# A change to a kernel

A Trainium2 kernel in Tile. Each change is traced through the code before it is run; then its result is given, and at the end why.

## The inputs

The reference program's inputs, by name, type and shape:

~~~text
x: float32 [3125, 256]
src: int32 [53125]
dst: int32 [53125]
edge_type_16: int32 [53125]
edge_weight: float32 [53125]
L0_gnn_thetas: float32 [3, 256, 256]
L0_gnn_phis: float32 [3, 256, 256]
L0_gnn_gammas: float32 [3, 256]
L0_gnn_betas: float32 [3, 256]
L1_gnn_basis1: float32 [8, 256, 256]
L1_gnn_att1: float32 [16, 8]
L1_gnn_root1: float32 [256, 256]
L1_gnn_bias1: float32 [256]
L1_gnn_ln1_g: float32 [256]
L1_gnn_ln1_b: float32 [256]
L1_gnn_basis2: float32 [8, 256, 256]
L1_gnn_att2: float32 [16, 8]
L1_gnn_root2: float32 [256, 256]
L1_gnn_bias2: float32 [256]
L1_gnn_ln2_g: float32 [256]
L1_gnn_ln2_b: float32 [256]
L2_gnn_W: float32 [256, 256]
L2_gnn_b: float32 [256]
L3_gnn_Wqkv: float32 [256, 768]
L3_gnn_bqkv: float32 [768]
L3_gnn_ln_attn_g: float32 [256]
L3_gnn_ln_attn_b: float32 [256]
L3_gnn_ln_res_g: float32 [256]
L3_gnn_ln_res_b: float32 [256]
L3_gnn_W_in: float32 [256, 1024]
L3_gnn_b_in: float32 [1024]
L3_gnn_W_out: float32 [1024, 256]
L3_gnn_b_out: float32 [256]
~~~

## The kernel

This version passes the check below. Parts that the changes do not touch are left out, as marked.

~~~python
from contextlib import ExitStack
import numpy as np
import concourse.bass as bass
import concourse.tile as tile
from concourse import mybir
from concourse._compat import with_exitstack
F32 = mybir.dt.float32
BF = mybir.dt.bfloat16
I32 = mybir.dt.int32
AF = mybir.ActivationFunctionType
OP = mybir.AluOpType
AX = mybir.AxisListType
PSUM = bass.MemoryType.PSUM
DRAM = bass.MemoryType.DRAM
N = 3125
# ... lines 16 to 28 stand in the diff
    win = []
    for c in range(nch):
        n0 = 128 * c // kp
        n1 = min((128 * c + 127) // kp, nr - 1)
        win.append((n0, n1))
    return win
WIN = [windows(KP[j], NRS[j]) for j in range(T)]
NCH = [len(w) for w in WIN]
WID = [max(b - a + 1 for a, b in w) for w in WIN]
CO = [sum(NCH[:j]) for j in range(T)]
SC = sum(NCH)
MOFF, _o = {}, 0
for _j in range(T):
    if (KP[_j], NRS[_j]) not in MOFF:
        MOFF[(KP[_j], NRS[_j])] = _o
        _o += NCH[_j] * WID[_j]
MTOT = _o
def emask_np():
    m = np.zeros((128, MTOT), np.float32)
    for j in range(T):
        kp, o, w = KP[j], MOFF[(KP[j], NRS[j])], WID[j]
        for c, (n0, n1) in enumerate(WIN[j]):
            for e in range(128):
                n = (128 * c + e) // kp
                if n <= n1:
                    m[e, o + c * w + n - n0] = 1.0
# ... lines 55 to 61 stand in the diff
    if parts is not None:
        p = [p[0], parts]
    return bass.AP(tensor=a.tensor, offset=a.offset + off, ap=[p] + [list(f) for f in free])
class Kern:
    def __init__(self, tc, ins, out, stop=None):
        self.tc, self.nc, self.i, self.out, self.stop = tc, tc.nc, ins, out, stop
        self.done = False
    def gather(self, out, table, idx, axis=0):
        self.nc.gpsimd.indirect_dma_start(
            out=out, out_offset=None, in_=table,
            in_offset=bass.IndirectOffsetOnAxis(ap=idx, axis=axis))
    def run(self):
        with ExitStack() as ctx:
            self.top(ctx)
    def top(self, ctx):
        tc, nc = self.tc, self.nc
        self.cst = ctx.enter_context(tc.tile_pool(name="cst", bufs=1))
        self.dr = ctx.enter_context(tc.tile_pool(name="dr", bufs=1, space=DRAM))
        self.constants()
        self.pos = self.cst.tile([128, S], I32, name="pos_nm")
        self.mask = self.cst.tile([128, S], F32, name="mask_nm")
        self.nperm = self.cst.tile([128, T], I32, name="nperm")
        self.nf = self.cst.tile([128, T], F32, name="nf")
        self.key = self.cst.tile([128, T], F32, name="keyp")
        self.flg = self.cst.tile([128, 2 * T + 5], F32, name="flg")
# ... lines 87 to 104 stand in the diff
                    self.pre(c2)
                ep = c0.enter_context(tc.tile_pool(name="em", bufs=1, side="right"))
                self.coef = ep.tile([128, SC, 16], F32, name="coef")
                self.emi = ep.tile([128, SC], I32, name="emi")
                with ExitStack() as c2:
                    self.L0(c2)
                if self.done:
                    self.xpc.close()
                    return
            with ExitStack() as c1:
                self.L1(c1)
            if self.done:
                self.xpc.close()
                return
        with ExitStack() as c1:
            self.L23(c1)
        self.xpc.close()
        if self.done:
            return
        bad = self.cst.tile([1, 1], I32, name="bad")
        with tc.tile_pool(name="fin", bufs=1) as fp, tc.tile_pool(name="finp", bufs=1, space=PSUM) as fpp:
            fs = fp.tile([128, 1], F32, name="fs")
            nc.vector.tensor_reduce(fs, self.flg, AX.X, OP.add)
            ps = fpp.tile([1, 1], F32, name="fps")
            nc.tensor.matmul(ps, fs, self.ones[:, 0:1], start=True, stop=True)
            nc.vector.tensor_scalar(bad, ps, 0.0, None, OP.is_gt)
        rv = nc.values_load(bad[0:1, 0:1], min_val=0, max_val=1)
        with tc.If(rv > 0):
            with ExitStack() as c1:
                self.slow(c1)
    def dump(self, tiles, key):
        if self.stop != key:
            return False
        for j in range(T):
            nr = NRS[j]
# ... lines 140 to 142 left out
    def scatter(self, src, j):
        nr = NRS[j]
# ... lines 145 to 147 left out
    def constants(self):
        nc, cst = self.nc, self.cst
        it = cst.tile([128, 128], I32, name="it_pf")
        nc.gpsimd.iota(it, pattern=[[1, 128]], base=0, channel_multiplier=-1)
        self.ident = cst.tile([128, 128], F32, name="ident")
        nc.vector.tensor_scalar(self.ident, it, 0.0, None, OP.is_equal)
        self.uincl = cst.tile([128, 128], F32, name="uincl")
        nc.vector.tensor_scalar(self.uincl, it, 0.0, None, OP.is_ge)
        self.ustr = cst.tile([128, 128], F32, name="ustr")
        nc.vector.tensor_scalar(self.ustr, it, 0.0, None, OP.is_gt)
        self.ltstr = cst.tile([64, 64], F32, name="ltstr")
        nc.vector.tensor_scalar(self.ltstr, it[:64, :64], 0.0, None, OP.is_lt)
        self.sh64 = cst.tile([64, 128], F32, name="sh64")
        nc.vector.tensor_scalar(self.sh64, it[:64, :], 64.0, None, OP.is_equal)
        self.ones = cst.tile([128, 128], F32, name="ones")
        nc.vector.memset(self.ones, 1.0)
        self.ioc = cst.tile([128, 128], F32, name="ioc")
        nc.gpsimd.iota(self.ioc, pattern=[[1, 128]], base=0, channel_multiplier=0,
                       allow_small_or_imprecise_dtypes=True)
        self.iocb = cst.tile([128, 128], BF, name="iocb")
        nc.vector.tensor_copy(self.iocb, self.ioc)
        self.iop = cst.tile([128, 1], F32, name="iop")
        nc.gpsimd.iota(self.iop, pattern=[[0, 1]], base=0, channel_multiplier=1,
                       allow_small_or_imprecise_dtypes=True)
        self.kcb = cst.tile([128, T], F32, name="kcb")
        for j in range(T):
            nc.vector.memset(self.kcb[:, j:j + 1], float((PADF - KS[j] - 1) * 3))
        self.real = cst.tile([128, T], F32, name="real")
        nc.vector.memset(self.real, 1.0)
        nc.vector.tensor_scalar(self.real[:, T - 1:T], self.iop, 53.0, None, OP.is_lt)
    def wL0(self, ctx):
# ... lines 179 to 186 left out
        with tc.tile_pool(name="w0l", bufs=2) as lp, tc.tile_pool(name="w0p", bufs=2, space=PSUM) as pp:
            for l in range(3):
                th = lp.tile([128, 2, 256], F32, name="th")
                ph = lp.tile([128, 2, 256], F32, name="ph")
                nc.scalar.dma_start(th, self.i["L0_gnn_thetas"][l].rearrange("(o p) f -> p o f", p=128))
                nc.scalar.dma_start(ph, self.i["L0_gnn_phis"][l].rearrange("(o p) f -> p o f", p=128))
                nc.vector.tensor_tensor(ph, ph, th, OP.subtract)
                for s, w in enumerate((th, ph)):
                    ps = pp.tile([128, 2, 256], F32, name="wps")
                    for o in range(2):
                        for k in range(2):
                            nc.tensor.transpose(ps[:, k, o * 128:(o + 1) * 128], w[:, o, k * 128:(k + 1) * 128], self.ident)
                    nc.scalar.copy(self.w0[l][:, :, s * 256:(s + 1) * 256], ps)
    def pre(self, ctx):
        nc, tc = self.nc, self.tc
        p = ctx.enter_context(tc.tile_pool(name="pre", bufs=1))
        pp = ctx.enter_context(tc.tile_pool(name="prep", bufs=2, space=PSUM))
        p2 = ctx.enter_context(tc.tile_pool(name="prep2", bufs=2, space=PSUM))
        dsti = p.tile([EP, EC + 1], I32, name="dsti")
        nc.vector.memset(dsti[:, EC:EC + 1], -1)
        nc.sync.dma_start(dsti[:, :EC], self.i["dst"].rearrange("(p c) -> p c", p=EP))
        raw = p.tile([EP, 3, EC], I32, name="raw")
        nc.sync.dma_start(raw[:, 0, :], self.i["src"].rearrange("(p c) -> p c", p=EP))
        nc.sync.dma_start(raw[:, 1, :], self.i["edge_type_16"].rearrange("(p c) -> p c", p=EP))
# ... lines 211 to 217 stand in the diff
        nc.vector.tensor_scalar(lo_i, dsti, 63, None, OP.bitwise_and)
        nc.vector.tensor_copy(lob, lo_i)
        nc.vector.tensor_scalar(lo_i, dsti, 6, None, OP.arith_shift_right)
        nc.vector.tensor_copy(hib, lo_i)
        hctx = ExitStack()
        hp = hctx.enter_context(tc.tile_pool(name="hist", bufs=1))
        ohl = hp.tile([EP, 64, EC + 1], BF, name="ohl")
        ohh = hp.tile([EP, 49, EC + 1], BF, name="ohh")
        for v in range(64):
            nc.vector.tensor_scalar(ohl[:, v, :], lob, float(v), None, OP.is_equal)
        for v in range(49):
            nc.vector.tensor_scalar(ohh[:, v, :], hib, float(v), None, OP.is_equal)
        tabi = p.tile([EP, EC, 3], F32, name="tabi")
        nc.scalar.copy(tabi[:, :, 0], raw[:, 0, :])
        nc.scalar.copy(tabi[:, :, 1], raw[:, 1, :])
        nc.scalar.copy(tabi[:, :, 2], raw[:, 2, :].bitcast(F32))
        zt = p.tile([1, PADF * 3], F32, name="zt")
        nc.vector.memset(zt, -1.0)
        nc.sync.dma_start(self.etab[0:PADF * 3].rearrange("(a b) -> a b", a=1), zt)
        nc.sync.dma_start(self.etab[(PADF + E) * 3:].rearrange("(a b) -> a b", a=1), zt)
# ... lines 238 to 244 stand in the diff
            nc.scalar.copy(xTo[:, :, c * 128:c * 128 + nr], tp[:, :, :nr])
        cps = pp.tile([64, 49], F32, name="cps", tag="sm")
        for c in range(EC):
            nc.tensor.matmul(cps, ohl[:, :, c], ohh[:, :, c], start=(c == 0), stop=(c == EC - 1))
        c64 = p.tile([64, 49], F32, name="c64")
        nc.vector.tensor_copy(c64, cps)
        hctx.close()
# ... lines 252 to 258 stand in the diff
            nc.scalar.copy(pt[:nr, c, :256], pq[:nr])
        cp = pp.tile([128, T], F32, name="cp", tag="sm")
        nc.tensor.matmul(cp, self.ident[:64, :], bc(c64, [[2, 25]]), start=True, stop=False)
        nc.tensor.matmul(cp[:, :24], self.sh64, bc(c64, [[2, 24]], off=1), start=False, stop=True)
        cnt = p.tile([128, T], F32, name="cnt")
        nc.vector.tensor_copy(cnt, cp)
        cum = p.tile([128, T], F32, name="cum")
        nc.vector.memset(cum[:, 0:1], 0.0)
        for h in range(1, T):
            nc.vector.tensor_tensor(cum[:, h:h + 1], cum[:, h - 1:h], cnt[:, h - 1:h], OP.add)
        ep = pp.tile([128, T], F32, name="ep", tag="sm")
        nc.tensor.matmul(ep, self.uincl, cnt, start=True, stop=False)
        nc.tensor.matmul(ep, self.ones, cum, start=False, stop=True)
        epi = p.tile([128, T], I32, name="epi")
        nc.vector.tensor_copy(epi, ep)
        pay = p.tile([128, T, 5], BF, name="pay")
        e0 = p.tile([128, T], I32, name="e0")
        nc.vector.tensor_scalar(e0, epi, 255, None, OP.bitwise_and)
        nc.vector.tensor_copy(pay[:, :, 0], e0)
        nc.vector.tensor_scalar(e0, epi, 8, None, OP.arith_shift_right)
        nc.vector.tensor_copy(pay[:, :, 1], e0)
        nc.vector.tensor_copy(pay[:, :, 3], bc(self.iop, [[0, T]]))
        nc.vector.tensor_copy(pay[:, :, 4], self.ioc[:, :T])
        kb = p.tile([128, T], F32, name="kb")
        nc.vector.tensor_scalar(kb, cnt, 63.0, 1.0, OP.min, OP.max)
        nc.vector.tensor_tensor(kb, kb, self.real, OP.mult)
        nc.vector.tensor_copy(pay[:, :, 2], kb)
        oh = pl.tile([128, T, 64], BF, name="ohk")
        nc.vector.tensor_tensor(oh, bc(pay, [[5, T], [0, 64]], off=2), bc(self.iocb, [[0, T], [1, 64]]), OP.is_equal)
        ce = p.tile([128, T + 1, 64], BF, name="ce")
        nc.vector.memset(ce[:, 0], 0.0)
        for h in range(T):
            nc.vector.tensor_tensor(ce[:, h + 1], ce[:, h], oh[:, h], OP.add)
        rr = p.tile([128, 64], F32, name="rr")
        nc.vector.tensor_copy(rr, ce[:, T])
        tk = pp.tile([64, 1], F32, name="tk", tag="sm")
        nc.tensor.matmul(tk, rr, self.ones[:, 0:1], start=True, stop=True)
        tb = p.tile([64, 128], F32, name="tb")
        nc.vector.tensor_copy(tb, bc(tk, [[0, 128]]))
        bp = pp.tile([128, 64], F32, name="bp", tag="sm")
        nc.tensor.matmul(bp, self.ustr, rr, start=True, stop=False)
        nc.tensor.matmul(bp, tb, self.ltstr, start=False, stop=True)
        b_s = p.tile([128, 64], F32, name="b_s")
        nc.vector.tensor_copy(b_s, bp)
        w = p.tile([128, T, 64], F32, name="w")
        nc.vector.tensor_tensor(w, ce[:, :T], bc(b_s, [[0, T], [1, 64]]), OP.add)
# ... lines 305 to 313 stand in the diff
        nc.vector.tensor_scalar(pli, posi, 127, None, OP.bitwise_and)
        nc.vector.tensor_copy(plo, pli)
        phi_ = p.tile([128, T], I32, name="phi")
        nc.vector.tensor_scalar(phi_, posi, 7, None, OP.arith_shift_right)
        nc.vector.tensor_copy(phb, phi_)
        ohj = p.tile([128, T, T], BF, name="ohj")
        nc.vector.tensor_tensor(ohj, bc(phb, [[1, T], [0, T]]), bc(self.iocb, [[0, T], [1, T]]), OP.is_equal)
        mvp = p.tile([128, T, 5, T], BF, name="mvp")
        nc.vector.tensor_tensor(mvp, bc(ohj, [[T, T], [0, 5], [1, T]]), bc(pay, [[5, T], [1, 5], [0, T]]), OP.mult)
        ohr = p.tile([128, T, 128], BF, name="ohr")
        ip = pp.tile([128, 5, T], F32, name="ip", tag="sm")
        for c in range(T):
            nc.vector.tensor_scalar(ohr[:, c], self.iocb, plo[:, c:c + 1], None, OP.is_equal)
            nc.tensor.matmul(ip, ohr[:, c], mvp[:, c], start=(c == 0), stop=(c == T - 1))
        ip_s = p.tile([128, 5, T], F32, name="ip_s")
        nc.vector.tensor_copy(ip_s, ip)
        ef = p.tile([128, T], F32, name="ef")
        nc.vector.scalar_tensor_tensor(ef, ip_s[:, 1], 256.0, ip_s[:, 0], OP.mult, OP.add)
        nc.vector.scalar_tensor_tensor(self.idxb, ef, 3.0, self.kcb, OP.mult, OP.add)
        nc.vector.scalar_tensor_tensor(self.nf, ip_s[:, 4], 128.0, ip_s[:, 3], OP.mult, OP.add)
        nc.vector.tensor_copy(self.nperm, self.nf)
        nc.vector.tensor_copy(self.key, ip_s[:, 2])
        t0 = self.tabs[0]
        nc.sync.dma_start(t0[:1536].rearrange("(c p) d -> p c d", p=128), pt[:, :12])
        nc.scalar.dma_start(t0[1536:3072].rearrange("(c p) d -> p c d", p=128), pt[:, 12:24])
        nc.scalar.dma_start(t0[3072:3125], pt[:53, 24])
    def spawn(self, gen):
        self.pend.append(gen)
    def tick(self, n=1, pend=None):
        pend = self.pend if pend is None else pend
        for _ in range(n):
            for g in list(pend):
# ... lines 346 to 352 left out
    def L0(self, ctx):
# ... lines 354 to 356 left out
        wk = ctx.enter_context(tc.tile_pool(name="l0w", bufs=2))
# ... lines 358 to 361 left out
        ep = ctx.enter_context(tc.tile_pool(name="emp", bufs=2))
# ... lines 363 to 370 left out
        def checks():
# ... lines 372 to 375 left out
            with tc.tile_pool(name="chk", bufs=1) as cp:
                sd = cp.tile([EP, 3, EC], I32, name="c_sd")
                nc.sync.dma_start(sd[:, 0], self.i["src"].rearrange("(p c) -> p c", p=EP))
                nc.sync.dma_start(sd[:, 1], self.i["dst"].rearrange("(p c) -> p c", p=EP))
                nc.vector.memset(sd[:, 2], N)
# ... lines 381 to 385 left out
                a = cp.tile([EP, 2, EC], I32, name="c_a")
                q = cp.tile([EP, 2, EC], I32, name="c_q")
                g = cp.tile([EP, 2, EC], I32, name="c_g")
# ... lines 389 to 391 left out
                ri = cp.tile([EP, 2, 4], I32, name="c_ri")
# ... lines 393 to 414 left out
        def fetch(j):
            K, nr = KS[j], NRS[j]
            blk = bp.tile([128, KS[0] + 1, 3], F32, name="blk")
# ... lines 418 to 420 left out
            self.gather(blk[:nr, :K + 1].rearrange("p a b -> p (a b)"), view, self.idxb[:nr, j:j + 1], axis=1)
            m = self.mask[:nr, SO[j]:SO[j] + K]
            nc.vector.tensor_scalar(m, self.ioc[:nr, :K], self.key[:nr, j:j + 1], float(K + 1), OP.add, OP.is_ge)
            d = bp.tile([128, KS[0]], F32, name="dsel")
            sel = bp.tile([128, KS[0]], I32, name="sel")
# ... lines 426 to 428 left out
        def fetch2(j):
            K, nr, blk = KS[j], NRS[j], blks[j]
# ... lines 431 to 439 left out
        def fetch_x(j):
            nr = NRS[j]
            self.gather(self.xp[j][:nr], self.i["x"], self.nperm[:nr, j:j + 1])
# ... lines 443 to 445 left out
            for k in range(2):
                nc.tensor.transpose(tp[:, k, :nr], self.xp[j][:nr, k * 128:(k + 1) * 128], self.ident[:nr, :nr])
            yield
            nc.scalar.copy(self.xT[:, :, j * 128:j * 128 + nr], tp[:, :, :nr])
        def emprep(j):
            kp, nch, nr = KP[j], NCH[j], NRS[j]
# ... lines 452 to 459 left out
            nc.vector.tensor_copy(self.emi[:, CO[j]:CO[j] + nch], ps[:, :nch])
            for c0 in range(0, nch, 8):
                g = min(8, nch - c0)
                et = ep.tile([16, 1024], F32, name="et16")
                ew = ep.tile([16, 1024], F32, name="ew16")
                nc.sync.dma_start(et[:, :g * 128], fl[1, c0 * 128:(c0 + g) * 128].partition_broadcast(16))
                nc.sync.dma_start(ew[:, :g * 128], fl[2, c0 * 128:(c0 + g) * 128].partition_broadcast(16))
                yield
                nc.vector.scalar_tensor_tensor(et[:, :g * 128], et[:, :g * 128], self.iop[:16], ew[:, :g * 128], OP.is_equal, OP.mult)
                q0 = (-(c0 * 128) + kp - 1) % kp
# ... lines 470 to 476 left out
                nc.scalar.copy(self.coef[:, CO[j] + c0:CO[j] + c0 + g].rearrange("p c b -> p (c b)"), ps[:, :g * 16])
        def epil(l, j, acc, stat):
            K, nr = KS[j], NRS[j]
            pq = pq_.tile([128, 512], F32, name="pq")
            for k in range(2):
                nc.tensor.matmul(pq[:nr], self.xT[:, k, j * 128:j * 128 + nr], self.w0[l][:, k, :], start=(k == 0), stop=(k == 1))
# ... lines 483 to 491 left out
            nc.scalar.activation(self.xT[:, :, j * 128:j * 128 + nr], tp[:, :, :nr], AF.Relu)
            yield
            for k in range(2):
                nc.vector.bn_stats(stat[:, k, j], self.xT[:, k, j * 128:j * 128 + nr])
        def x1gen(j):
            nr = NRS[j]
            tp = tp_.tile([128, 2, 128], F32, name="tp")
            for k in range(2):
                nc.tensor.transpose(tp[:nr, k, :], self.xT[:, k, j * 128:j * 128 + nr], self.ident)
            yield
            u = wk.tile([128, 256], F32, name="ptl", bufs=4)
            nc.vector.tensor_tensor(u[:nr], tp[:nr].rearrange("p a b -> p (a b)"), self.xp[j][:nr], OP.add)
            yield from self.ln(wk, u[:nr], self.xp[j][:nr], nr)
            nc.sync.dma_start(self.x1t[j * 128:j * 128 + nr], self.xp[j][:nr])
            yield
            yield from self.tr(tp_, self.xp[j], self.xT[:, :, j * 128:j * 128 + nr], nr)
        for l in range(3):
            stat = st.tile([128, 2, T, 6], F32, name=f"stat{l}")
            rl = 257 if l == 0 else 256
            if l == 0:
                fetch(0)
                fetch(1)
            for j in range(T):
                K, nr = KS[j], NRS[j]
                if l == 0:
                    if j + 2 < T:
                        fetch(j + 2)
                    self.spawn(fetch_x(j))
                    fetch2(j)
                if l == 1:
                    self.spawn(emprep(j))
                acc = wk.tile([128, 4, 256], F32, name="acc", bufs=3)
                prev = None
                for ci, k0 in enumerate(range(0, K, 4)):
                    g = min(4, K - k0)
# ... lines 527 to 533 stand in the diff
                        prev = t
                    elif ci == 1:
                        nc.vector.tensor_tensor(acc[:nr, :g], prev[:nr, :g, :256], t[:nr, :g, :256], OP.max)
                        if g < 4:
                            nc.vector.tensor_copy(acc[:nr, g:], prev[:nr, g:, :256])
                    else:
                        nc.vector.tensor_tensor(acc[:nr, :g], acc[:nr, :g], t[:nr, :g, :256], OP.max)
                    self.tick()
                if l == 0:
                    nc.vector.tensor_copy(self.pos[:nr, SO[j]:SO[j] + K], fls[j][:nr, 0, :K])
                    nc.sync.dma_start(self.fl[j].rearrange("d (p k) -> p d k", p=128), fls[j][:, :, :K + 1])
                    if j == 3:
                        checks()
                self.spawn(epil(l, j, acc, stat))
            self.drain()
            mv = st.tile([128, 2, 2], F32, name=f"mv{l}")
            for k in range(2):
                nc.vector.bn_aggr(mv[:, k], stat[:, k].rearrange("p a b -> p (a b)"))
            sc = st.tile([128, 2, 2], F32, name=f"sc{l}")
            ve = st.tile([128, 2], F32, name=f"ve{l}")
            nc.vector.tensor_scalar(ve, mv[:, :, 1], EPS, None, OP.add)
            nc.scalar.activation(ve, ve, AF.Sqrt)
            nc.vector.reciprocal(ve, ve)
# ... lines 557 to 564 stand in the diff
                    nr = NRS[j]
                    if l < 2:
                        pq = pp_.tile([128, 256], F32, name="pp")
                        for k in range(2):
                            nc.tensor.matmul(pq[:nr], self.xT[:, k, j * 128:j * 128 + nr], self.w0[l + 1][:, k, :256], start=(k == 0), stop=(k == 1))
                        ptl = wk.tile([128, 256], F32, name="ptl", bufs=4)
                        nc.vector.tensor_copy(ptl[:nr], pq[:nr])
                        nc.sync.dma_start(self.tabs[l + 1][j * 128:j * 128 + nr], ptl[:nr])
                    else:
                        self.spawn(x1gen(j))
                        self.tick()
            self.drain()
        self.dump(self.xp, "x1")
    def ln(self, pool, u, out, nr):
        nc = self.nc
        st = pool.tile([128, 6], F32, name="ln_st", bufs=4)
        mv = pool.tile([128, 2], F32, name="ln_mv", bufs=4)
        rs = pool.tile([128, 1], F32, name="ln_rs", bufs=4)
        nc.vector.bn_stats(st[:nr], u)
        nc.vector.bn_aggr(mv[:nr], st[:nr])
        nc.vector.tensor_scalar(rs[:nr], mv[:nr, 1:2], EPS, None, OP.add)
        nc.scalar.activation(rs[:nr], rs[:nr], AF.Sqrt)
        yield
        nc.vector.reciprocal(rs[:nr], rs[:nr])
        nc.vector.tensor_scalar(out, u, mv[:nr, 0:1], rs[:nr], OP.subtract, OP.mult)
    def tr(self, psp, src, dst, nr, name="tp"):
# ... lines 591 to 603 left out
    def L1(self, ctx):
# ... lines 605 to 627 left out
        self.dinv = self.cst.tile([128, T], F32, name="dinv")
# ... lines 629 to 632 left out
        wk = ctx.enter_context(tc.tile_pool(name="l1k", bufs=2))
# ... lines 634 to 636 left out
        def epil(li, j, zt, zs, halves):
            nr = NRS[j]
# ... lines 639 to 641 left out
            for h in range(2):
                nc.tensor.matmul(y2[:nr], self.xT[:, h, j * 128:j * 128 + nr], root[li][:, h], start=(h == 0), stop=False)
# ... lines 644 to 659 left out
            if li == 0:
                hh = wk.tile([128, 256], F32, name="hh")
                nc.scalar.activation(hh[:nr], t[:nr], AF.Relu)
                nc.sync.dma_start(self.h1t[j * 128:j * 128 + nr], hh[:nr])
                yield
                yield from self.tr(yp_, hh, self.xT[:, :, j * 128:j * 128 + nr], nr)
            else:
                nc.vector.scalar_tensor_tensor(u[:nr], t[:nr], 0.0, self.xp[j][:nr], OP.max, OP.add)
                yield from self.ln(wk, u[:nr], self.xp[j][:nr], nr)
                yield
                xt = wk.tile([128, 2, 128], F32, name="xt")
                yield from self.tr(yp_, self.xp[j], xt[:, :, :nr], nr)
                yw = yp_.tile([128, 256], F32, name="yw")
                for h in range(2):
                    nc.tensor.matmul(yw[:nr], xt[:, h, :nr], w2[:, h], start=(h == 0), stop=(h == 1))
                yield
                hh = wk.tile([128, 256], F32, name="hh")
                nc.scalar.activation(hh[:nr], yw[:nr], AF.Copy, scale=self.dinv[:nr, j:j + 1])
                nc.sync.dma_start(self.yt[j * 128:j * 128 + nr], hh[:nr])
        for li in range(2):
            table = (self.x1t, self.h1t)[li]
            for j in range(T):
                K, kp, nr, nch, wd = KS[j], KP[j], NRS[j], NCH[j], WID[j]
                mv = wk.tile([128, mvw], F32, name="mv")
                o = MOFF[(kp, nr)]
                nc.vector.tensor_tensor(
                    mv[:, :nch * wd * 8].rearrange("p (c w b) -> p c w b", c=nch, w=wd),
                    bc(em, [[wd, nch], [1, wd], [0, 8]], off=o),
                    bc(self.coef, [[16, nch], [0, wd], [1, 8]], off=CO[j] * 16 + li * 8), OP.mult)
                halves = [(0, min(nr, 64))] + ([(64, nr)] if nr > 64 else [])
                zt = [zp_.tile([128, 2, 512], F32, name="z") for _ in halves]
                first = [True, True]
                zs = wk.tile([128, 2, 8, 128], F32, name="zs")
# ... lines 693 to 699 stand in the diff
                        if s0 >= s1:
                            continue
                        for h in range(2):
                            off = (c * wd + s0 - n0) * 8
                            nc.tensor.matmul(zt[q][:, h, (s0 - a) * 8:(s1 - a) * 8], g[:, h * 128:(h + 1) * 128],
                                             mv[:, off:off + (s1 - s0) * 8],
                                             start=first[q], stop=True, skip_group_check=True)
                        first[q] = False
                    if done == 0 and len(halves) == 2 and n1 >= 64 and (c + 1 == nch or WIN[j][c + 1][0] >= 64):
                        self.evac(zs, zt, halves, 0)
                        done = 1
                    if c % 2 == 1 or kp < 16:
                        self.tick()
                self.spawn(epil(li, j, zt, zs, halves))
            self.drain()
        self.dump(self.xp, "x2")
    def evac(self, zs, zt, halves, q):
        a, b = halves[q]
        for h in range(2):
            self.nc.scalar.copy(zs[:, h, :, a:b], bc(zt[q], [[1, 8], [8, b - a]], off=h * 512))
    def L23(self, ctx):
        nc, tc = self.nc, self.tc
        wp = ctx.enter_context(tc.tile_pool(name="l3w", bufs=1))
        b2 = self.bcl(wp, "b2", self.i["L2_gnn_b"])
# ... lines 724 to 742 left out
        with tc.tile_pool(name="l3wp", bufs=1, space=PSUM) as pp:
# ... lines 744 to 759 left out
        with ExitStack() as c1:
            gp = c1.enter_context(tc.tile_pool(name="l2g", bufs=10))
            wk = c1.enter_context(tc.tile_pool(name="l2k", bufs=3))
            pp = c1.enter_context(tc.tile_pool(name="l2p", bufs=2, space=PSUM))
            def epil2(j, acc):
                nr = NRS[j]
                u = wk.tile([128, 256], F32, name="u")
                nc.vector.scalar_tensor_tensor(u[:nr], acc[:nr], self.dinv[:nr, j:j + 1], b2[:nr], OP.mult, OP.add)
                nc.vector.scalar_tensor_tensor(u[:nr], u[:nr], 0.0, self.xp[j][:nr], OP.max, OP.add)
                yield from self.ln(wk, u[:nr], self.xp[j][:nr], nr)
                h = wk.tile([128, 256], F32, name="h")
                yield from self.ln(wk, self.xp[j][:nr], h[:nr], nr)
                yield
                ht = wk.tile([128, 2, 128], F32, name="ht")
                yield from self.tr(pp, h, ht[:, :, :nr], nr)
                qp = pp.tile([128, 768], F32, name="qp")
                for a, b in ((0, 512), (512, 768)):
                    for k in range(2):
                        nc.tensor.matmul(qp[:nr, a:b], ht[:, k, :nr], wq[:, k, a:b], start=(k == 0), stop=False)
                    nc.tensor.matmul(qp[:nr, a:b], self.ones[0:1, :nr], bq[:, a:b], start=False, stop=True)
                yield
                qs = wk.tile([128, 768], F32, name="qs")
                nc.scalar.copy(qs[:nr, :512], qp[:nr, :512])
                nc.scalar.copy(qs[:nr, 512:], qp[:nr, 512:])
                nc.sync.dma_start(self.qvt[j * 128:j * 128 + nr], qs[:nr, :512])
                nc.sync.dma_start(self.kt[j * 128:j * 128 + nr], qs[:nr, 512:])
            for j in range(T):
                K, nr = KS[j], NRS[j]
                acc = wk.tile([128, 256], F32, name="acc", bufs=4)
                nc.sync.dma_start(acc[:nr], self.yt[j * 128:j * 128 + nr])
                nc.vector.tensor_scalar(acc[:nr], acc[:nr], 2.0, None, OP.mult)
                for k0 in range(0, K, 4):
# ... lines 792 to 798 stand in the diff
            self.drain()
            if self.dump(self.xp, "x3"):
                return
        self.pend2 = []
        self.vd = self.vg = 0
        gp = ctx.enter_context(tc.tile_pool(name="l3g", bufs=12))
        wk = ctx.enter_context(tc.tile_pool(name="l3k", bufs=2))
        pp = ctx.enter_context(tc.tile_pool(name="l3p", bufs=1, space=PSUM))
        def lna(u, out, nr):
            st = wk.tile([128, 6], F32, name="la_st", bufs=4)
            mv = wk.tile([128, 2], F32, name="la_mv", bufs=4)
            rs = wk.tile([128, 2], F32, name="la_rs", bufs=4)
            nc.vector.bn_stats(st[:nr], u)
            nc.vector.bn_aggr(mv[:nr], st[:nr])
            nc.vector.tensor_scalar(rs[:nr, 0:1], mv[:nr, 1:2], EPS, None, OP.add)
            nc.scalar.activation(rs[:nr, 0:1], rs[:nr, 0:1], AF.Sqrt)
            yield
            nc.vector.reciprocal(rs[:nr, 0:1], rs[:nr, 0:1])
            nc.vector.scalar_tensor_tensor(rs[:nr, 1:2], mv[:nr, 0:1], -1.0, rs[:nr, 0:1], OP.mult, OP.mult)
            yield
            nc.scalar.activation(out, u, AF.Identity, bias=rs[:nr, 1:2], scale=rs[:nr, 0:1])
        def score(g, kk, k0, gn, sc, nr):
            pr = wk.tile([128, 4, 256], F32, name="pr", bufs=5)
            nc.vector.tensor_tensor(pr[:nr, :gn], g[:nr, :gn, :256], bc(kk, [[0, gn], [1, 256]], parts=nr), OP.mult)
            nc.vector.tensor_reduce(sc[:nr, k0:k0 + gn], pr[:nr, :gn].rearrange("p g (h d) -> p g h d", d=32), AX.X, OP.add)
        def epil3(j, sc, mb, groups):
            K, nr = KS[j], NRS[j]
# ... lines 826 to 846 left out
        def post3(j, ap_, m):
            nr = NRS[j]
# ... lines 849 to 852 left out
            nc.vector.tensor_tensor(xx[:nr], xx[:nr], self.xp[j][:nr], OP.add)
# ... lines 854 to 857 left out
            yt = wk.tile([128, 2, 128], F32, name="yt")
            yield from self.tr(pp, y, yt[:, :, :nr], nr)
            hp = pp.tile([128, 8, 128], F32, name="hp")
            gt = wk.tile([128, 8, 128], F32, name="gt")
            for f in range(8):
                for k in range(2):
                    nc.tensor.matmul(hp[:, f, :nr], win[:, k, f * 128:(f + 1) * 128], yt[:, k, :nr], start=(k == 0), stop=(k == 1))
# ... lines 865 to 872 left out
            nc.tensor.matmul(op[:nr], self.ident[:nr, :nr], self.xp[j][:nr], start=False, stop=False)
            for f in range(8):
                nc.tensor.matmul(op[:nr], gt[:, f, :nr], wout[:, f], start=False, stop=(f == 7))
            yield
            nc.vector.tensor_tensor(xx[:nr], op[:nr], xx[:nr], OP.add)
            fo = wk.tile([128, 256], F32, name="fo")
            yield from lna(xx[:nr], fo[:nr], nr)
            yield
            self.scatter(fo[:nr], j)
        for j in ORD3:
            K, nr = KS[j], NRS[j]
            kk = wk.tile([128, 256], F32, name="kk", bufs=3)
            nc.sync.dma_start(kk[:nr], self.kt[j * 128:j * 128 + nr])
            mb = wk.tile([128, KS[0]], F32, name="mb", bufs=3)
            nc.vector.tensor_scalar(mb[:nr, :K], self.mask[:nr, SO[j]:SO[j] + K], 1e30, -1e30, OP.mult, OP.add)
            sc = wk.tile([128, KP[0], 8], F32, name="sc", bufs=3)
            groups = []
            for k0 in range(0, K + 1, 4):
                gn = min(4, K + 1 - k0)
                while self.vg - self.vd >= 12:
                    self.tick(1)
                self.vg += 1
                g = gp.tile([128, 4, 512], F32, name="g3")
                for k in range(gn):
                    if k0 + k == 0:
# ... lines 898 to 904 stand in the diff
                self.tick(1 if K > 14 else 2, self.pend2)
            self.spawn(epil3(j, sc, mb, groups))
        while self.pend or self.pend2:
            self.tick(2)
            self.tick(1, self.pend2)
    def slow(self, ctx):
        nc, tc = self.nc, self.tc
        P, C = EP, EC
        NT = 25
        big = ctx.enter_context(tc.tile_pool(name="sb", bufs=1))
        edst = big.tile([P, 4, C], I32, name="s_e")
        for k, n in enumerate(("src", "dst", "edge_type_16")):
            nc.sync.dma_start(edst[:, k], self.i[n].rearrange("(p c) -> p c", p=P))
        nc.vector.tensor_scalar(edst[:, 3], edst[:, 0], 16.0, None, OP.mult)
        nc.vector.tensor_tensor(edst[:, 3], edst[:, 3], edst[:, 2], OP.add)
        efl = big.tile([P, 2, C], F32, name="s_f")
        nc.vector.tensor_copy(efl[:, 0], edst[:, 1])
        nc.sync.dma_start(efl[:, 1], self.i["edge_weight"].rearrange("(p c) -> p c", p=P))
        xs = big.tile([P, NT, 256], F32, name="s_x")
        nc.sync.dma_start(xs, self.i["x"].rearrange("(t p) d -> p t d", p=P))
        dr = ctx.enter_context(tc.tile_pool(name="sdr", bufs=1, space=DRAM))
        tab = dr.tile([N, 256], F32, name="s_tab")
        htab = dr.tile([N, 4096], F32, name="s_h")
        qvt = dr.tile([N, 768], F32, name="s_qkv")
        scd = dr.tile([E, 8], F32, name="s_sc")
        mtd = dr.tile([N, 8], F32, name="s_m")
# ... lines 931 to 939 left out
        def segsum(acc, width, build):
            with tc.tile_pool(name="sgg", bufs=2) as g, tc.tile_pool(name="sg1", bufs=1) as g1:
                io = g1.tile([P, N], F32, name="s_io")
                nc.gpsimd.iota(io, pattern=[[1, N]], base=0, channel_multiplier=0, allow_small_or_imprecise_dtypes=True)
                nc.vector.memset(acc, 0.0)
                with tc.For_i(0, C, 1) as c:
                    ix = g.tile([P, 4], I32, name="s_ix")
# ... lines 947 to 951 left out
                    oh = g.tile([P, N], F32, name="s_oh")
# ... lines 953 to 957 left out
        with tc.tile_pool(name="sl0", bufs=1) as b0:
            with ExitStack() as c1:
                self.wL0(c1)
                hT = b0.tile([128, 2, N], F32, name="s_hT")
                pT = b0.tile([128, 2, N], F32, name="s_pT")
                qT = b0.tile([128, 2, N], F32, name="s_qT")
                aT = b0.tile([128, 2, N], F32, name="s_aT")
                for t in range(NT):
                    trn(xs[:, t], hT[:, :, t * P:(t + 1) * P])
                for l in range(3):
                    for c0 in range(0, N, 512):
                        c1_ = min(c0 + 512, N)
                        for w, dst in enumerate((pT, qT)):
                            for o in range(2):
                                ps = ps2.tile([128, 512], F32, name="s_ps")
                                for k in range(2):
                                    nc.tensor.matmul(ps[:, :c1_ - c0], self.w0[l][:, k, w * 256 + o * 128:w * 256 + (o + 1) * 128],
                                                     hT[:, k, c0:c1_], start=(k == 0), stop=(k == 1))
                                nc.scalar.copy(dst[:, o, c0:c1_], ps[:, :c1_ - c0])
                    nc.vector.memset(aT, -3e38)
                    with tc.For_i(0, E, P) as i:
                        sd = sm.tile([1, 2, P], I32, name="s_sd")
                        nc.sync.dma_start(sd[:, 0], self.i["src"][bass.ds(i, P)].rearrange("(a b) -> a b", a=1))
                        nc.sync.dma_start(sd[:, 1], self.i["dst"][bass.ds(i, P)].rearrange("(a b) -> a b", a=1))
                        for u in range(P):
                            rs = nc.vector.value_load(sd[0:1, 0, u:u + 1], min_val=0, max_val=N - 1)
                            rd = nc.vector.value_load(sd[0:1, 1, u:u + 1], min_val=0, max_val=N - 1)
# ... lines 985 to 990 left out
                    for k in range(2):
                        for q, c0 in enumerate(range(0, N, 512)):
                            nc.vector.bn_stats(stt[:, k, q], aT[:, k, c0:min(c0 + 512, N)])
# ... lines 994 to 1011 left out
        with tc.tile_pool(name="sl1", bufs=1) as b1:
            nc.vector.tensor_copy(hs, xs)
            for li in (1, 2):
                with tc.tile_pool(name="sl1w", bufs=1) as bw, tc.tile_pool(name="sl1k", bufs=1) as bk:
# ... lines 1016 to 1034 left out
                def bm(g, c, ix, fx, msg):
                    gx = g.tile([P, 256], F32, name="s_gx")
                    self.gather(gx, htab.rearrange("n (r d) -> (n r) d", r=16), ix[:, 3:4])
# ... lines 1038 to 1040 left out
                with tc.tile_pool(name="sl1p", bufs=1) as bw, tc.tile_pool(name="sl1q", bufs=2) as bk:
# ... lines 1042 to 1070 left out
        def gather_tab(g, c, ix, fx, msg):
            self.gather(msg, tab[:], ix[:, 0:1])
        with tc.tile_pool(name="sl2", bufs=1) as bw, tc.tile_pool(name="sl2k", bufs=2) as bk:
# ... lines 1074 to 1091 left out
        with tc.tile_pool(name="sl3", bufs=1) as bw, tc.tile_pool(name="sl3k", bufs=2) as bk:
# ... lines 1093 to 1097 left out
            for t in range(NT):
# ... lines 1099 to 1111 left out
                nc.sync.dma_start(qvt[t * P:(t + 1) * P], qk)
            scv = scd.rearrange("(p c) h -> p c h", p=P)
            with tc.For_i(0, C, 1) as c:
                ix = sm.tile([P, 2], I32, name="s_ix2")
# ... lines 1116 to 1118 left out
                self.gather(gs, qvt[:], ix[:, 0:1])
                self.gather(gd, qvt[:], ix[:, 1:2])
# ... lines 1121 to 1124 left out
            with tc.tile_pool(name="s_m1", bufs=1) as mp:
                mt = mp.tile([8, N], F32, name="s_mt")
                nc.vector.memset(mt, -3e38)
                with tc.For_i(0, E, P) as i:
                    sd = sm.tile([1, 2, P], I32, name="s_sd")
# ... lines 1130 to 1136 left out
                    for u in range(P):
                        rd = nc.vector.value_load(sd[0:1, 1, u:u + 1], min_val=0, max_val=N - 1)
# ... lines 1139 to 1145 left out
            def bm3(g, c, ix, fx, msg):
                gx = g.tile([P, 768], F32, name="s_g3")
                self.gather(gx, qvt[:], ix[:, 0:1])
                gm = g.tile([P, 8], F32, name="s_gm")
                self.gather(gm, mtd[:], ix[:, 1:2])
# ... lines 1151 to 1158 left out
        with tc.tile_pool(name="sl4", bufs=1) as bw, tc.tile_pool(name="sl4k", bufs=2) as bk:
# ... lines 1160 to 1169 left out
            for t in range(NT):
# ... lines 1171 to 1183 left out
                yt = bk.tile([128, 2, P], F32, name="s_yt")
                trn(y, yt)
                gt = bk.tile([128, 8, P], F32, name="s_gt")
                for f in range(8):
                    ps = ps2.tile([128, 512], F32, name="s_ps")
                    for k in range(2):
                        nc.tensor.matmul(ps[:, :P], win[:, k, f * 128:(f + 1) * 128], yt[:, k], start=(k == 0), stop=(k == 1))
# ... lines 1191 to 1204 left out
def kernel(**inputs):
# ... lines 1206 to 1213 left out
    out = nc.dram_tensor("out_0_dram", (N, D), F32, kind="ExternalOutput").ap()
# ... lines 1215 to 1218 left out
~~~

## The check

Each version is built for the chip and then run in the instruction-level simulator with its race detector on. The run must end, and the outputs must be finite and agree with the reference within bounds. A version can fail by a data race, a semaphore race, a deadlock, NaN or inf, wrong values, a read of memory that it has not written, or a refusal by the build. The simulator fills memory that was never written with NaN and refuses most reads of bytes that still belong to an earlier tile. Tile gives a tile its slot at its first write; tiles of one tag take their slots in the order in which the code first writes them, while other ready work may be reordered; a deadlock over slots is found when the kernel is built.

## Change 1, to the kernel above

~~~diff
--- before.py
+++ after.py
@@ -16,13 +16,17 @@
 E = 53125
 D = 256
 T = 25
-KS = [42, 24, 22, 21, 20, 20, 19, 18, 18, 17, 17, 17, 16, 16, 15, 15, 14, 14, 14, 13, 13, 12, 11, 10, 9]
-NRS = [128] * 24 + [53]
+KS = [40, 24, 22, 21, 20, 19, 19, 18, 18, 17, 17, 17, 16, 16, 15, 15, 14, 14, 14, 13, 13, 12, 11, 10, 9]
+R = 127
+NRS = [R] * 24 + [N - 24 * R]
+NP = (T - 1) * 128 + NRS[-1]
+NRO = [128] * 24 + [53]
 SO = [sum(KS[:j]) for j in range(T)]
 S = sum(KS)
 EP, EC = 125, 425
 PADF = 48
 EPS = 1e-5
+NEG = -3e38
 KP = [k + 1 for k in KS]
 def windows(kp, nr):
     nch = -(-nr * kp // 128)
@@ -55,7 +59,7 @@
     return m
 def extra():
     return {"emask": emask_np()}
-ORD3 = [22, 0] + list(range(1, 22)) + [23, 24]
+ORD3 = list(range(24, 0, -1)) + [0]
 def bc(t, free, off=0, parts=None):
     a = t if isinstance(t, bass.AP) else t[:]
     p = list(a.ap[0])
@@ -87,18 +91,25 @@
         nc.vector.memset(self.flg, 0.0)
         self.idxb = self.cst.tile([128, T], I32, name="idxb")
         self.etab = self.dr.tile([(2 * PADF + E) * 3], F32, name="etab")
-        self.tabs = [self.dr.tile([T * 128, 257 if l == 0 else 256], F32, name=f"ptab{l}") for l in range(3)]
-        self.x1t = self.dr.tile([T * 128, 256], F32, name="x1t")
-        self.h1t = self.dr.tile([T * 128, 256], F32, name="h1t")
-        self.yt = self.dr.tile([T * 128, 256], F32, name="yt")
-        self.qvt = self.dr.tile([T * 128, 512], F32, name="qvt")
-        self.kt = self.dr.tile([T * 128, 256], F32, name="kt")
+        self.tabs = [self.dr.tile([NP, 257 if l == 0 else 256], F32, name=f"ptab{l}") for l in range(3)]
+        self.x1t = self.dr.tile([NP, 256], F32, name="x1t")
+        self.h1t = self.dr.tile([NP, 256], F32, name="h1t")
+        self.yt = self.dr.tile([NP, 256], F32, name="yt")
+        self.qvt = self.dr.tile([NP, 512], F32, name="qvt")
+        self.kt = self.dr.tile([NP, 256], F32, name="kt")
         self.fl = [self.dr.tile([3, 128 * KP[j]], F32, name=f"fl{j}") for j in range(T)]
+        pad = self.cst.tile([T - 1, 2, 256], F32, name="pad")
+        nc.gpsimd.memset(pad[:, 0], NEG)
+        nc.gpsimd.memset(pad[:, 1], 0.0)
+        for t, v in ((self.tabs[1], 0), (self.tabs[2], 0), (self.x1t, 1), (self.h1t, 1), (self.yt, 1),
+                     (self.qvt[:, :256], 1), (self.qvt[:, 256:], 1)):
+            nc.sync.dma_start(t[:(T - 1) * 128].rearrange("(t r) d -> t r d", r=128)[:, R], pad[:, v])
         self.xpc = ExitStack()
         xpp = self.xpc.enter_context(tc.tile_pool(name="xpp", bufs=1, side="right"))
         self.xp = [xpp.tile([128, D], F32, name=f"xp{j}") for j in range(T)]
         with ExitStack() as c0:
             self.xT = c0.enter_context(tc.tile_pool(name="xTp", bufs=1, side="right")).tile([128, 2, T * 128], F32, name="xT")
+            nc.gpsimd.memset(self.xT, 0.0)
             with ExitStack() as c1:
                 self.wL0(c1)
                 with ExitStack() as c2:
@@ -211,7 +222,7 @@
         nc.sync.dma_start(raw[:, 2, :].bitcast(F32), self.i["edge_weight"].rearrange("(p c) -> p c", p=EP))
         xi = self.i["x"]
         for c in range(T):
-            nc.scalar.dma_start(self.xp[c][:NRS[c]], xi[c * 128:c * 128 + NRS[c]])
+            nc.scalar.dma_start(self.xp[c][:NRO[c]], xi[c * 128:c * 128 + NRO[c]])
         lo_i = p.tile([EP, EC + 1], I32, name="lo_i")
         lob = p.tile([EP, EC + 1], BF, name="lob")
         hib = p.tile([EP, EC + 1], BF, name="hib")
@@ -238,7 +249,7 @@
         nc.sync.dma_start(self.etab[PADF * 3:(PADF + E) * 3].rearrange("(p c) -> p c", p=EP), tabi.rearrange("p c d -> p (c d)"))
         xTo = self.xT
         for c in range(T):
-            nr = NRS[c]
+            nr = NRO[c]
             tp = p2.tile([128, 2, 128], F32, name="tp")
             for k in range(2):
                 nc.tensor.transpose(tp[:, k, :nr], self.xp[c][:nr, k * 128:(k + 1) * 128], self.ident[:nr, :nr])
@@ -252,7 +263,7 @@
         pl = ctx.enter_context(tc.tile_pool(name="prel", bufs=1))
         pt = pl.tile([128, T, 257], F32, name="pt")
         for c in range(T):
-            nr = NRS[c]
+            nr = NRO[c]
             pq = p2.tile([128, 256], F32, name="pq")
             for k in range(2):
                 nc.tensor.matmul(pq[:nr], xTo[:, k, c * 128:c * 128 + nr], self.w0[0][:, k, :256], start=(k == 0), stop=(k == 1))
@@ -305,9 +316,12 @@
         nc.vector.tensor_tensor(w, w, oh, OP.mult)
         posf = p.tile([128, T], F32, name="posf")
         nc.vector.tensor_reduce(posf, w, AX.X, OP.add)
-        nc.vector.tensor_copy(pt[:, :, 256], posf)
         posi = p.tile([128, T], I32, name="posi")
-        nc.vector.tensor_copy(posi, posf)
+        rkt = p.tile([128, T], I32, name="rkt")
+        nc.vector.tensor_scalar(rkt, posf, 129.0, 64.0, OP.mult, OP.add)
+        nc.vector.tensor_scalar(rkt, rkt, 14, None, OP.arith_shift_right)
+        nc.vector.tensor_tensor(posi, posf, rkt, OP.add)
+        nc.vector.tensor_copy(pt[:, :, 256], posi)
         pli = p.tile([128, T], I32, name="pli")
         plo = p.tile([128, T], F32, name="plo")
         phb = p.tile([128, T], BF, name="phb")
@@ -527,7 +541,7 @@
                     t = gp.tile([128, 4, 257], F32, name="g")
                     for k in range(g):
                         idx = sels[j][:nr, k0 + k:k0 + k + 1] if l == 0 else self.pos[:nr, SO[j] + k0 + k:SO[j] + k0 + k + 1]
-                        self.gather(t[:nr, k, :rl], self.tabs[l][:N], idx)
+                        self.gather(t[:nr, k, :rl], self.tabs[l][:N] if l == 0 else self.tabs[l][:], idx)
                     if l == 0:
                         nc.scalar.copy(fls[j][:nr, 0, k0:k0 + g], t[:nr, :g, 256])
                     if ci == 0:
@@ -557,8 +571,8 @@
             nc.vector.tensor_tensor(sc[:, 0], ve, self.gam[:, l], OP.mult)
             nc.vector.tensor_tensor(ve, mv[:, :, 0], sc[:, 0], OP.mult)
             nc.vector.tensor_tensor(sc[:, 1], self.bet[:, l], ve, OP.subtract)
-            for c0 in range(0, N, 512):
-                c1 = min(c0 + 512, N)
+            for c0 in range(0, NP, 512):
+                c1 = min(c0 + 512, NP)
                 for k in range(2):
                     nc.scalar.activation(self.xT[:, k, c0:c1], self.xT[:, k, c0:c1], AF.Relu, bias=sc[:, 1, k:k + 1], scale=sc[:, 0, k:k + 1])
                 for j in range(c0 // 128, (c1 + 127) // 128):
@@ -693,7 +707,7 @@
                 done = 0
                 for c in range(nch):
                     g = gp.tile([128, 256], F32, name="gx")
-                    self.gather(g, table[:N], self.emi[:, CO[j] + c:CO[j] + c + 1])
+                    self.gather(g, table[:], self.emi[:, CO[j] + c:CO[j] + c + 1])
                     n0, n1 = WIN[j][c]
                     for q, (a, b) in enumerate(halves):
                         s0, s1 = max(n0, a), min(n1 + 1, b)
@@ -792,7 +806,7 @@
                     g = gp.tile([128, 4, 256], F32, name="g2")
                     for k in range(min(4, K - k0)):
                         s = SO[j] + k0 + k
-                        self.gather(g[:nr, k], self.yt[:N], self.pos[:nr, s:s + 1])
+                        self.gather(g[:nr, k], self.yt[:], self.pos[:nr, s:s + 1])
                         nc.vector.scalar_tensor_tensor(acc[:nr], g[:nr, k], self.mask[:nr, s:s + 1], acc[:nr], OP.mult, OP.add)
                     self.tick()
                 self.spawn(epil2(j, acc))
@@ -898,7 +912,7 @@
                         nc.sync.dma_start(g[:nr, 0], self.qvt[j * 128:j * 128 + nr])
                         continue
                     s = SO[j] + k0 + k - 1
-                    self.gather(g[:nr, k], self.qvt[:N], self.pos[:nr, s:s + 1])
+                    self.gather(g[:nr, k], self.qvt[:], self.pos[:nr, s:s + 1])
                 groups.append((g, k0, gn))
                 score(g, kk, k0, gn, sc, nr)
                 self.tick(2)
~~~

### Trace

1. Hunks in order.
 - Constants: `KS[0]` 42→40, `KS[5]` 20→19, `NRS` becomes 24×127 + 77, `NP` = 24·128+77 = 3149, `NRO` keeps 128/53, `NEG` is new.
 - `ORD3`: tiles 24 down to 0.
 - `top`: DRAM tables get `NP` rows. New `cst` tile `pad` [24,2,256] F32, two GpSimd memsets, seven DMAs into row 127 of each block, a GpSimd memset of `xT`.
 - `pre`: original-order loops use `NRO`. New tile `rkt` in pool `p`, and `posi` = rank + rank//127. `pt[:, :, 256]` comes from `posi`.
 - L0, L1, L2, L3: gathers take whole tables, and the batch-norm loop runs to `NP`.

2. Rank mapping. `rkt` = (129·r+64)>>14. For r = 127t, 129·127t = 16384t − t, and t ≤ 24 < 64, so the quotient is t. For r = 127t−1 the sum is 16384t − t − 65, giving t−1. At r = 126: 16318, giving 0. At 127: 16447, giving 1. At 3048: 393256, giving 24. At 3124: 403060, giving 24, so `posi` = 3148 = NP−1. The products stay far below 2^24, so fp32 is exact. The 75 dummy ranks 3125..3199 map to 3149..3224. From 3175 the high part is 25, which matches no column of `ohj` and drops out. The mapping is right.

3. Row 127 of each block gets zero in `ip`, so `nperm`, `key` and `idxb` are finite there. Readers such as `self.idxb[:nr, j:j + 1]` stop at 127. `constants` keeps 53 for original-order dummies, which is correct.

4. Table coverage. `tabs[0]` still holds original node order, rows 0..3124, and its gather keeps `[:N]`. For `tabs[1]`, rows j·128..j·128+126 come from `ptl`, row 127 from `pad[:, 0]`, and the last block fills 3072..3148. `x1t`, `h1t`, `yt` and both halves of `qvt` are covered likewise. `kt` has unwritten row-127 entries, but its read is `self.kt[j * 128:j * 128 + nr]`. Could a gather hit an unwritten row? Printed lines give every row of each whole-table operand a writer, all tracked by Tile.

5. Pad DMA shape: `t[:3072].rearrange("(t r) d -> t r d", r=128)[:, R]` is [24,256], and `pad[:, v]` is [24,256] on 24 partitions. The source memsets precede it. Legal.

6. `xT`: `pre` writes columns 0..3124 in original order, then `fetch_x` overwrites each block's first `nr` columns. Column 127 of a block keeps an old finite value. Activation over `0..NP` reads 3148, written by tile 24 and by the memset. `bn_stats` reads `j * 128:j * 128 + nr` only, so spare columns do not enter the statistics. Closed.

7. L1 windows: tile 24 has kp=10, nch=ceil(770/128)=7, halves (0,64),(64,77). A full tile has halves (0,64),(64,127). Offset (127−64)·8 = 504 fits 512, and `evac` reads b−a = 63 groups, those written. Elements past row 126 have zero in `emask`. How `fls` rows past `nr` get values is left out (431–439).

8. `ORD3` and slots. Tile 0 needs 41/4→11 `g3` groups, below the 12 the guard admits. The start is 3,3,3,4 groups. Does a fourth `sc` (bufs=3) come too early? Six ticks per small tile give `epil3(24)` twelve advances before tile 21 starts. The old tail 20,21,23,24 was comparably dense, yet the yields of `epil3` and `post3` are partly left out, so no cycle can be established. Smaller `KS[0]` trims `sc` and `mb`.

9. Lower `KS`: a degree above the bound should raise `flg` and take `slow`. The flag lines are left out, so nothing is shown wrong.

10. New instructions: `tensor_scalar` to I32, an integer shift, and a mixed-dtype add. These sit on VectorE in SBUF, and the file already shifts I32 and adds BF to F32. `nc.gpsimd.memset` targets SBUF. No PSUM use by GpSimd.

11. Space: `pad` adds 2·256·4 = 2048 bytes per partition in `cst`, alive throughout. Where is the tightest place? In `pre` while `hist` is open. Pools are added whole (bufs=1, one slot per name), each tile padded to 32 bytes per partition.

12. `cst` before the change: `it`, `ident`, `uincl`, `ustr`, `sh64`, `ones`, `ioc` at 512 = 3584; `ltstr` and `iocb` 512; `iop` 32; `kcb` and `real` 256; `pos` and `mask` 2·1824 = 3648; `nperm`, `nf`, `key`, `idxb` 512; `flg` 224; `dinv` 128; `bad` 32. Sum 8928. Then `xp` 25·1024 = 25600, `xT` 2·3200·4 = 25600, and `w0` 3·4096 = 12288 by its use as [128,2,512] F32. `gam` and `bet`, about 64, are inferred since their allocation is left out. Subtotal 72480.

13. Pool `p`: `dsti` 1728, `raw` 5120, `lo_i` 1728, `lob` and `hib` 1728, `tabi` 5120, `zt` 576: 16000. `c64` 224, `cnt`/`cum`/`epi` 384, `pay` 256, `e0`/`kb` 256, `ce` 3328, `rr`/`tb`/`b_s` 1024, `w` 6400: 27872. `posf`/`posi`/`pli`/`plo` 512, `phb` 64, `phi` 128, `ohj` 1280, `mvp` 6272, `ohr` 6400, `ip_s` 512, `ef` 128: 43168.

14. `hist`: `ohl` 64·426·2 = 54528, `ohh` 49·426·2 = 41748→41760. Sum 96288. Total before: 72480+43168+96288 = 211936.

15. The Trainium skill's SBUF page gives 224 KiB active less 16 KiB of descriptor scratch, about 208 KiB = 212992 bytes. The old version fits with 1056 to spare, which agrees with its passing. After: `pad` +2048 and `rkt` +128; `pos` and `mask` at 451·4 = 1804 still pad to 1824. Total 214112, over by 1120.

16. Could `p`'s later tiles share bytes with `hist`? `p` is opened before `hist` and outlives it. `pt` is put in a separate pool `prel` opened only after `hctx.close()`, an arrangement that makes sense if a pool's whole size is held below the pools opened on it. If slots were instead placed by lifetime across pools, the sum would not bind; the printed lines do not settle that.

17. Weighing. Arithmetic, padding rows, table coverage, windows and operand legality close. Slot order in L3 stays unproven. The strongest fault is the space sum: `pad` takes 2 KiB where about 1 KiB was free while the histogram one-hots are alive. It would be met first, at allocation. The forecast is a refusal by the build for lack of SBUF, with residual doubt over the hidden `wL0` sizes and pool placement.

Verdict before the run: the build refuses it (chance of passing: 36 in 100).

### Result

The version was refused by the build.

~~~text
ValueError: Not enough space for pool "hist" with 94.03125 kb per partition, max_allocated=0 in MemoryType.SB. There was 93.03125 kb per partition left
  Pool allocated at kernel.py:234
  line 1230, in kernel: emit(tc, args, out)
  line 1213, in emit: Kern(tc, ins, out, stop).run()
  line 78, in run: with ExitStack() as ctx:
~~~

## Trying a fix

Steps 14 and 15 found it: pool "hist" wants 94.03125 kb, the 96288 bytes counted there, and 93.03125 kb are left, 1024 bytes short. `pad` holds 2048 bytes of `cst` throughout, though only the seven early DMAs read it. It needs a pool that closes behind them.

~~~diff
--- before.py
+++ after.py
@@ -99,10 +99,11 @@
         self.kt = self.dr.tile([NP, 256], F32, name="kt")
         self.fl = [self.dr.tile([3, 128 * KP[j]], F32, name=f"fl{j}") for j in range(T)]
-        pad = self.cst.tile([T - 1, 2, 256], F32, name="pad")
-        nc.gpsimd.memset(pad[:, 0], NEG)
-        nc.gpsimd.memset(pad[:, 1], 0.0)
-        for t, v in ((self.tabs[1], 0), (self.tabs[2], 0), (self.x1t, 1), (self.h1t, 1), (self.yt, 1),
-                     (self.qvt[:, :256], 1), (self.qvt[:, 256:], 1)):
-            nc.sync.dma_start(t[:(T - 1) * 128].rearrange("(t r) d -> t r d", r=128)[:, R], pad[:, v])
+        with tc.tile_pool(name="padp", bufs=1) as pdp:
+            pad = pdp.tile([T - 1, 2, 256], F32, name="pad")
+            nc.gpsimd.memset(pad[:, 0], NEG)
+            nc.gpsimd.memset(pad[:, 1], 0.0)
+            for t, v in ((self.tabs[1], 0), (self.tabs[2], 0), (self.x1t, 1), (self.h1t, 1), (self.yt, 1),
+                         (self.qvt[:, :256], 1), (self.qvt[:, 256:], 1)):
+                nc.sync.dma_start(t[:(T - 1) * 128].rearrange("(t r) d -> t r d", r=128)[:, R], pad[:, v])
         self.xpc = ExitStack()
         xpp = self.xpc.enter_context(tc.tile_pool(name="xpp", bufs=1, side="right"))
~~~

Closing `padp` returns 2048 bytes before `hist` opens, so 1024 should remain where 1024 were missing. A later tile on those bytes must wait for the seven DMAs, which Tile tracks. The larger risk was hidden by the refusal: the new `ORD3` starts with short tiles, whose slots with three buffers depend on left-out yields, and the rows past `nr` in `fls` rest on left-out lines. These leave the outcome only moderately likely to be a pass. Chance of passing: 62 in 100.

The patched version passed the check.

The pass confirms that 2048 returned bytes let "hist" fit and that no further check fails; it was not run on a chip. The patch cures the fault for the check. It keeps every fill of the padding rows, and later tiles placed on the bytes of `pad` wait for its DMAs. The new `ORD3` and the rows of `fls` past `nr` raised nothing, though no run tested them alone.

## Why change 1 failed

The rule comes from the message: a pool needs its whole size beside every pool still open. Before the change the room was small but enough. Counted back from the shortfall, with `pad`'s 2048 and `rkt`'s 128 bytes added and 64 given back by `pos` and `mask` as `S` falls from 427 to 424, the first kernel had 1088 bytes spare.

On a chip. The build refuses this version, so no program exists and nothing reaches a chip.

The trace in hindsight. The forecast was right. Step 11 named `pad` and the tightest place, step 13 counted pool `p`, and step 14 gave the exact size of `hist`.

Step 12 is false at "`pos` and `mask` 2·1824 = 3648": the old `KS` sums to 427, so 1708 pads to 1728, 3456 for both. The `cst` sum is 8736 and the subtotal 72288. Step 14's "211936" becomes 211744. Step 15's "451·4 = 1804 still pad to 1824" is 424·4 = 1696. Its "1056 to spare" becomes 1248, and "214112, over by 1120" becomes 213856, over by 864; the message gives 1024. The printed lines do not account for the last 160 bytes.

The `w0` and `gam`/`bet` sizes in step 12 were inferred from use. The result settles step 16: the sum binds. The patched version keeps the `ORD3` and lower `KS` that steps 8 and 9 left open, and it passed.

To carry over. When a change adds a tile to a pool, add up the padded bytes of all open pools at the point of that pool's lifetime where the sum is largest, and compare the tile's real use with that lifetime.
